# A change to a kernel

A Trainium2 kernel in Tile for eight cores. Each change is traced through the code before it is run; then its result is given, and at the end why.

## The inputs

From the reference program:

~~~python
kernel_name = 'mk_cond_resid_d2_seqx_r2_08221c'
~~~

The reference program's inputs, by name, type and shape, before any split over the cores:

~~~text
x: bfloat16 [4, 1024, 1024]
cond_2048: bfloat16 [4, 1024]
L0_cond_W_emb: bfloat16 [1024, 2048]
L0_cond_b_emb: bfloat16 [2048]
L0_cond_g_norm: bfloat16 [1024]
L0_cond_W_qkv: bfloat16 [1024, 3072]
L0_cond_g_q: bfloat16 [64]
L0_cond_g_k: bfloat16 [64]
L0_cond_W_out: bfloat16 [1024, 1024]
L1_cond_b: bfloat16 [1024]
~~~

## The kernel

This version passes the check below.

~~~python
import concourse.bass as bass
import concourse.tile as tile
from concourse import mybir
from concourse.libnrt import PhysicalAddress, get_dma_mask_from_physical, logical_to_physical_core_id
from concourse.masks import make_identity
BF = mybir.dt.bfloat16
F32 = mybir.dt.float32
A = mybir.AluOpType
AF = mybir.ActivationFunctionType
POOL = mybir.EngineType.Pool
SP = mybir.EngineType.SP
ALL = ("core_a", "core_b", "hbm")
PAIR = ("core_a", "core_b")
def input_shard_spec():
    return {
        "x": (PAIR, None, None),
        "L0_cond_W_emb": (None, ALL),
        "L0_cond_W_out": (None, "hbm"),
        "L1_cond_b": ("hbm",),
    }
def _target(arm, r):
    base = arm.logical - arm.logical % 8
    phys = logical_to_physical_core_id(base + r, arm.node_id_4)
    pa = PhysicalAddress.from_phys(phys, node_id=arm.node_id_4)
    return pa, get_dma_mask_from_physical(arm.pa.phys, phys)
def kernel(tc, ins, outs):
    nc = tc.nc
    x, cond = ins["x"], ins["cond_2048"]
    We, be = ins["L0_cond_W_emb"], ins["L0_cond_b_emb"]
    gn, Wqkv = ins["L0_cond_g_norm"], ins["L0_cond_W_qkv"]
    gq, gk = ins["L0_cond_g_q"], ins["L0_cond_g_k"]
    Wo, b1 = ins["L0_cond_W_out"], ins["L1_cond_b"]
    out = outs[0]
    pieces = [(0, 4), (512, 2), (768, 1), (896, 1)]
    gath = [nc.dram_tensor(f"gath{i}", [8, 128, n, 512], BF, kind="Internal") for i, (_, n) in enumerate(pieces)]
    qb = [(0, 512), (512, 256), (768, 256)]
    trips = [(0, 0, 4), (1, 0, 4), (2, 0, 3), (2, 3, 4)]
    pid = nc.partition_id()
    half = pid & 1
    ENG = mybir.EngineType
    with (
        tc.sbuf_pool(name="sb", bufs=1) as sb,
        tc.sbuf_pool(name="wk", bufs=2) as wk,
        tc.sbuf_pool(name="pt", bufs=3) as pt,
        tc.psum_pool(name="psS", bufs=2) as psS,
        tc.psum_pool(name="psA", bufs=4) as psA,
        tc.manual_schedule(engines={ENG.PE, ENG.Activation, ENG.DVE, ENG.Pool, ENG.SP}),
    ):
        ident = sb.tile([128, 128], BF, name="ident")
        rows = [sb.tile([128, 128], BF, name=f"rows{i}") for i in range(2)]
        We_s = sb.tile([128, 8, 256], BF, name="We_s")
        xt = [sb.tile([128, 1024], BF, name=f"xt{i}") for i in range(8)]
        W_s = [[sb.tile([128, 8, 256], BF, name=f"W{i}{j}") for j in range(2)] for i in range(2)]
        Wv = sb.tile([128, 8, 512], BF, name="Wv")
        Wo_s = [sb.tile([128, 4, 512], BF, name=f"Wo{i}") for i in range(2)]
        b1_s = sb.tile([128, 512], BF, name="b1_s")
        oT = [sb.tile([128, 4, n], BF, name=f"oT{i}") for i, (_, n) in enumerate(qb)]
        peer = [sb.tile([128, p1 - p0, qb[b][1]], BF, name=f"peer{i}") for i, (b, p0, p1) in enumerate(trips)]
        ssr = sb.tile([128, 8, 2], F32, name="ssr")
        ost = [sb.tile([128, n, 512], BF, name=f"ost{i}") for i, (_, n) in enumerate(pieces)]
        for t in rows:
            nc.vector.memset(t[:], 0.0)
        nc.scalar.dma_start(out=rows[0][0:32, :], in_=cond[:, :].rearrange("b (k c) -> (b k) c", c=128))
        nc.sync.dma_start(out=We_s[:], in_=We[:, :].rearrange("(k p) c -> p k c", p=128))
        nc.scalar.dma_start(out=rows[1][0:16, :], in_=be[:].rearrange("(r c) -> r c", c=128))
        nc.scalar.dma_start(out=rows[1][16:24, :], in_=gn[:].rearrange("(r c) -> r c", c=128))
        for w, g in enumerate((gq, gk)):
            nc.scalar.dma_start(
                out=rows[1][24 + w : 25 + w, :].rearrange("a (d c) -> a d c", d=2),
                in_=g[:].rearrange("(a d c) -> a d c", a=1, d=1).broadcast_to([1, 2, 64]),
            )
        nc.scalar.preload_act_table_set("natural_log_exp_and_others")
        xr = x[0, :, :].rearrange("(n p) d -> p n d", p=128)
        Wr = Wqkv[:, :].rearrange("(k p) c -> p k c", p=128)
        for i in range(4):
            nc.sync.dma_start(out=xt[i][:], in_=xr[:, i, :])
        for w in (1, 0):
            nc.sync.dma_start(out=W_s[w][0][:], in_=Wr[:, :, bass.ds(half * 512 + 1024 * w, 256)])
        for i in range(4, 8):
            nc.sync.dma_start(out=xt[i][:], in_=xr[:, i, :])
        nc.sync.dma_start(out=Wv[:], in_=Wr[:, :, bass.ds(half * 512 + 2048, 512)])
        for w in range(2):
            nc.sync.dma_start(out=W_s[w][1][:], in_=Wr[:, :, bass.ds(half * 512 + 1024 * w + 256, 256)])
        nc.sync.dma_start(
            out=Wo_s[0][:], in_=Wo[bass.ds(half * 512, 512), :].rearrange("(k p) c -> p k c", p=128)
        )
        nc.sync.dma_start(
            out=Wo_s[1][:], in_=Wo[bass.ds(512 - half * 512, 512), :].rearrange("(k p) c -> p k c", p=128)
        )
        nc.sync.dma_start(out=b1_s[:], in_=b1[:].rearrange("(a c) -> a c", a=1).broadcast_to([128, 512]))
        make_identity(nc, ident[:])
        e6 = sb.tile([128, 1], F32, name="e6")
        nc.vector.memset(e6[:], 1e-6)
        with tc.collective(
            replica_groups=[list(range(8))],
            shared_outs=[ssr[:], *[t[:] for t in peer], *[t[:, :, :, :] for t in gath]],
            sems=9,
        ) as cc:
            cps = psA.tile([128, 128], BF, name="cps", tag="acc")
            nc.tensor.transpose(cps[:], rows[0][:], ident[:])
            condT = sb.tile([128, 8, 4], BF, name="condT")
            nc.vector.tensor_copy(condT[:], cps[:, 0:32].rearrange("p (b k) -> p k b", b=4))
            eps = psA.tile([128, 2, 4], F32, name="eps", tag="acc")
            for c in range(2):
                for k in range(8):
                    nc.tensor.matmul(
                        eps[:, c, :],
                        We_s[:, k, 128 * c : 128 * c + 128],
                        condT[:, k, :],
                        start=(k == 0),
                        stop=(k == 7),
                    )
            ssm = sb.tile([128, 2, 4, 2], F32, name="ssm")
            nc.vector.tensor_copy(ssm[:], eps[:].unsqueeze(3).broadcast_to([128, 2, 4, 2]))
            inc = cc.remote_dma_broadcast_einops(
                ssr[:],
                ssm[:].rearrange("p c b d -> p c (b d)"),
                remote_sem=cc.sems[0],
                rearrange="R p c S -> S p R c",
            )
            cc.wait_inc(cc.sems[0], inc, acquire=[ssr[:]])
            ssx = sb.tile([128, 8], F32, name="ssx")
            rx = sb.tile([128, 8], F32, name="rx")
            xnT = sb.tile([128, 8, 1024], BF, name="xnT")
            dg = {}
            def x_stats(i):
                scr = wk.tile([128, 1024], BF, name="scr", tag=f"scr{i % 2}", bufs=1)
                if i % 2 == 0:
                    nc.scalar.activation(scr[:], xt[i][:], AF.Square, accum_out=ssx[:, i : i + 1])
                else:
                    nc.vector.scalar_tensor_tensor(
                        scr[:], xt[i][:], 1.0, xt[i][:], A.mult, A.mult, accum_out=ssx[:, i : i + 1]
                    )
            def x_rms(i):
                sl = slice(i, i + 1)
                nc.scalar.activation(rx[:, sl], ssx[:, sl], AF.Ln, scale=1.0 / 1024, bias=e6[:])
                nc.scalar.activation(rx[:, sl], rx[:, sl], AF.Exp, scale=-0.5)
                dg[i] = wk.tile([128, 128], BF, name=f"dg{i}", tag="dg", bufs=8)
                nc.vector.tensor_scalar(dg[i][:], ident[:], rx[:, sl], None, A.mult)
            def x_tr(ps, i, db):
                c = 128 * (i % 4)
                nc.tensor.matmul(
                    ps[:, c : c + 128], xt[i][:, 128 * db : 128 * db + 128], dg[i][:], start=True, stop=True
                )
            def x_mod(ps, th, db):
                dst = xnT[:, db, 512 * th : 512 * th + 512]
                if db % 2 == 0:
                    nc.vector.tensor_scalar(
                        dst, ps, s1[:, db : db + 1], ssb[:, 8 + db : 9 + db], A.mult, A.add
                    )
                else:
                    nc.scalar.activation(
                        dst, ps, AF.Identity, scale=s1[:, db : db + 1], bias=ssb[:, 8 + db : 9 + db]
                    )
            def x_banks(n):
                big = [psS.tile([128, 2, 512], F32, name="psxx", tag="S") for _ in range(2)]
                return [big[i // 2][:, i % 2, :] for i in range(4)] + [
                    psA.tile([128, 512], F32, name="psx", tag="acc")[:] for _ in range(n)
                ]
            for i in range(4):
                x_stats(i)
                if i:
                    x_rms(i - 1)
            x_rms(3)
            vps = psA.tile([128, 128], BF, name="vps", tag="acc")
            nc.tensor.transpose(vps[:], rows[1][:], ident[:])
            vec = sb.tile([128, 26], F32, name="vec")
            nc.vector.tensor_copy(vec[:], vps[:, 0:26])
            ssb = sb.tile([128, 16], F32, name="ssb")
            nc.vector.tensor_tensor(ssb[:], ssr[:].rearrange("p r c -> p (r c)"), vec[:, 0:16], A.add)
            s1 = sb.tile([128, 8], F32, name="s1")
            nc.vector.scalar_tensor_tensor(s1[:], ssb[:, 0:8], 1.0, vec[:, 16:24], A.add, A.mult)
            psx = x_banks(4)
            for i in range(4):
                for db in range(8):
                    x_tr(psx[db], i, db)
            for db in range(8):
                x_mod(psx[db], 0, db)
            msk = sb.tile([128, 4], BF, name="msk")
            gg = sb.tile([128, 1], F32, name="gg")
            g8 = sb.tile([128, 1], F32, name="g8")
            nc.gpsimd.tensor_tensor(gg[:], vec[:, 24:25], vec[:, 25:26], A.mult)
            nc.gpsimd.tensor_scalar(g8[:], gg[:], 0.125, None, A.mult)
            nc.gpsimd.tensor_tensor(gg[:], gg[:], gg[:], A.mult)
            nc.gpsimd.memset(msk[:], 0.0)
            for hh in range(2):
                sl = slice(64 * hh, 64 * hh + 64)
                nc.gpsimd.memset(msk[sl, hh : hh + 1], 1.0)
                nc.gpsimd.tensor_copy(msk[sl, 2 + hh : 3 + hh], gg[sl, :])
            V = sb.tile([128, 8, 8, 65], BF, name="V")
            nc.gpsimd.memset(V[:, :, :, 64:65], 1.0)
            xpT = sb.tile([128, 4, 1027], BF, name="xpT")
            nc.gpsimd.memset(xpT[:, :, 0:3], 0.0)
            dgc = sb.tile([128, 4, 4, 128], BF, name="dgc")
            wc = sb.tile([128, 4, 4], F32, name="wc")
            def late_consts(m):
                if m == 0:
                    nc.gpsimd.tensor_copy(wc[:], condT[:, bass.ds((nc.gpsimd.partition_id() & 1) * 4, 4), :])
                    nc.gpsimd.tensor_scalar(wc[:, :, 3:4], wc[:, :, 3:4], 1.0, None, A.add)
                for j in range(4):
                    nc.gpsimd.tensor_scalar(dgc[:, m, j, :], ident[:], wc[:, m, j : j + 1], None, A.mult)
                blk = Wo_s[0][:, m, 128 * m : 128 * m + 128]
                nc.gpsimd.tensor_tensor(blk, blk, ident[:], A.add)
            qT = [sb.tile([128, 1024], BF, name=f"qT{p}") for p in range(4)]
            kT = [sb.tile([128, 1024], BF, name=f"kT{p}") for p in range(4)]
            rk = sb.tile([128, 4, 8, 2], F32, name="rk")
            rq = sb.tile([128, 2, 4, 4, 2], BF, name="rq")
            G = sb.tile([128, 2, 4, 4, 2], F32, name="G")
            raw, sq, rb = {}, {}, {}
            def U(p, w, th, late=False):
                ps = psA.tile([128, 512], F32, name="psq", tag="acc")
                for k in range(8):
                    nc.tensor.matmul(
                        ps[:],
                        W_s[w][p // 2][:, k, 128 * (p % 2) : 128 * (p % 2) + 128],
                        xnT[:, k, 512 * th : 512 * th + 512],
                        start=(k == 0),
                        stop=(k == 7),
                    )
                def evac():
                    sq[p, w, th] = wk.tile([128, 512], BF, name="sq", tag="sq", bufs=4)
                    if w:
                        dst = kT[p][:, 512 * th : 512 * th + 512]
                    else:
                        raw[p, th] = wk.tile([128, 512], BF, name="raw", tag="raw", bufs=3)
                        dst = raw[p, th][:]
                    nc.scalar.activation(sq[p, w, th][:], ps[:], AF.Square)
                    nc.vector.tensor_copy(dst, ps[:])
                if late:
                    return evac
                evac()
            def NK(p, th):
                ssq = psA.tile([128, 4, 2], F32, name="ssk", tag="acc")
                for i in range(4):
                    nc.tensor.matmul(
                        ssq[:, i, :], sq[p, 1, th][:, 128 * i : 128 * i + 128], msk[:, 0:2], start=True, stop=True
                    )
                ln = wk.tile([128, 4, 2], F32, name="lnk", tag="ln")
                nc.scalar.activation(ln[:], ssq[:], AF.Ln, scale=1.0 / 64, bias=e6[:])
                nc.scalar.activation(rk[:, p, 4 * th : 4 * th + 4, :], ln[:], AF.Exp, scale=-0.5)
            def N1(p, th):
                ssq = psA.tile([128, 4, 4], F32, name="ssq", tag="acc")
                for i in range(4):
                    nc.tensor.matmul(
                        ssq[:, i, :], sq[p, 0, th][:, 128 * i : 128 * i + 128], msk[:], start=True, stop=True
                    )
                ln = wk.tile([128, 4, 2], F32, name="ln", tag="ln")
                nc.scalar.activation(ln[:], ssq[:, :, 0:2], AF.Ln, scale=1.0 / 64, bias=e6[:])
                nc.scalar.activation(rq[:, th, p, :, :], ln[:], AF.Exp, scale=-0.5)
                nc.vector.tensor_copy(G[:, th, p, :, :], ssq[:, :, 2:4])
                rb[p, th] = wk.tile([128, 4, 2, 64], BF, name="rb", tag="rb")
                nc.gpsimd.tensor_copy(
                    rb[p, th][:], rq[:, th, p, :, :].unsqueeze(3).broadcast_to([128, 4, 2, 64])
                )
            def N2(p, th):
                R = psA.tile([128, 512], F32, name="R", tag="acc")
                for i in range(4):
                    nc.tensor.matmul(
                        R[:, 128 * i : 128 * i + 128], rb[p, th][:, i, :, :], ident[:], start=True, stop=True
                    )
                nc.vector.scalar_tensor_tensor(
                    qT[p][:, 512 * th : 512 * th + 512], raw[p, th][:], g8[:], R[:], A.mult, A.mult
                )
            def VU(t):
                ps = psA.tile([128, 512], F32, name="psv", tag="acc")
                for k in range(8):
                    nc.tensor.matmul(
                        ps[:],
                        xnT[:, k, 128 * t : 128 * t + 128],
                        Wv[:, k, :],
                        start=(k == 0),
                        stop=(k == 7),
                    )
                nc.vector.tensor_copy(V[:, t, :, 0:64], ps[:].rearrange("p (h d) -> p h d", h=8))
            PT = {}
            def S(p, b):
                if b == 0:
                    PT[p] = pt.tile([128, 8, 2, 512], BF, name="PT", tag="PT")
                for kt in (2 * b, 2 * b + 1):
                    ps = psS.tile([128, 2, 512], F32, name="S", tag="S")
                    for hh in range(2):
                        sl = slice(64 * hh, 64 * hh + 64)
                        nc.tensor.matmul(
                            ps[:, hh, :], kT[p][sl, 128 * kt : 128 * kt + 128], qT[p][sl, 0:512], start=True, stop=True
                        )
                    for hh in range(2):
                        nc.scalar.activation(
                            PT[p][:, kt, hh, :], ps[:, hh, :], AF.Exp, scale=rk[:, p, kt, hh : hh + 1]
                        )
            def SQ(p, qq, b):
                if (p, qq) not in PT:
                    t = pt.tile([128, 2, 8, 2, 256], BF, name="PTq", tag="PT")
                    PT[p, qq], PT[p + 1, qq] = t[:, 0], t[:, 1]
                for kk in (4 * b, 4 * b + 2):
                    ps = psS.tile([128, 2, 2, 256], F32, name="S", tag="S")
                    for j in range(2):
                        for hh in range(2):
                            sl = slice(64 * hh, 64 * hh + 64)
                            nc.tensor.matmul(
                                ps[:, hh, j, :],
                                kT[p][sl, 128 * (kk + j) : 128 * (kk + j) + 128],
                                qT[p][sl, 512 + 256 * qq : 768 + 256 * qq],
                                start=True,
                                stop=True,
                            )
                    for j in range(2):
                        for hh in range(2):
                            nc.scalar.activation(
                                PT[p, qq][:, kk + j, hh, :],
                                ps[:, hh, j, :],
                                AF.Exp,
                                scale=rk[:, p, kk + j, hh : hh + 1],
                            )
            o_t = {}
            def PV(key, hh):
                p, n = (key, 4) if isinstance(key, int) else (key[0], 2)
                if hh == 0:
                    o_t[key] = wk.tile([128, 4, 128], BF, name="o", tag="o", bufs=3)
                o = o_t[key]
                ps = psA.tile([128, 4, 65], F32, name="pso", tag="acc")
                for a in range(n):
                    for kt in range(8):
                        nc.tensor.matmul(
                            ps[:, a, :],
                            PT[key][:, kt, hh, 128 * a : 128 * a + 128],
                            V[:, kt, 2 * p + hh, :],
                            start=(kt == 0),
                            stop=(kt == 7),
                        )
                rc = wk.tile([128, 4, 1], F32, name="rc", tag="rc")
                nc.vector.reciprocal(rc[:, 0:n, :], ps[:, 0:n, 64:65])
                nc.vector.tensor_tensor(
                    o[:, 0:n, 64 * hh : 64 * hh + 64],
                    ps[:, 0:n, 0:64],
                    rc[:, 0:n, :].broadcast_to([128, n, 64]),
                    A.mult,
                )
            def OT(key):
                p, n, b = (key, 4, 0) if isinstance(key, int) else (key[0], 2, 1 + key[1])
                tp = psA.tile([128, 512], BF, name="tp", tag="acc")
                for a in range(n):
                    nc.tensor.transpose(tp[:, 128 * a : 128 * a + 128], o_t[key][:, a, :], ident[:])
                nc.vector.tensor_copy(oT[b][:, p, :], tp[:, 0 : 128 * n])
            def send_o(i):
                b, p0, p1 = trips[i]
                for arm in tc.SwitchCoreId([POOL], n=128):
                    pa, mask = _target(arm, (arm.logical % 8) ^ 1)
                    cc.remote_dma(
                        peer[i][:],
                        oT[b][:, p0:p1, :],
                        remote_sem=cc.sems[1 + i],
                        pid=pa.pnc,
                        routing_id=pa.rid,
                        dma_engine_mask=mask,
                    )
                    cc.wait_inc(cc.sems[1 + i], bin(mask).count("1"), acquire=[peer[i][:]])
            ops = {}
            pe_half = nc.tensor.partition_id() & 1
            def OPa(b, m):
                t0, n = qb[b]
                ps = ops[b, m] = psA.tile([128, 512], F32, name="psu", tag="acc")
                ms = slice(128 * m, 128 * m + 128)
                for p in range(4):
                    nc.tensor.matmul(ps[:, 0:n], Wo_s[0][:, p, ms], oT[b][:, p, :], start=(p == 0), stop=False)
                for i in range(n // 128):
                    nc.tensor.matmul(
                        ps[:, 128 * i : 128 * i + 128],
                        xt[t0 // 128 + i][:, bass.ds(pe_half * 512 + 128 * m, 128)],
                        ident[:],
                        start=False,
                        stop=False,
                    )
            def OPb(i, m):
                b, p0, p1 = trips[i]
                t0, n = qb[b]
                ps = ops[b, m]
                ms = slice(128 * m, 128 * m + 128)
                for p in range(p0, p1):
                    nc.tensor.matmul(ps[:, 0:n], Wo_s[1][:, p, ms], peer[i][:, p - p0, :], start=False, stop=(p == 3))
                if p1 == 4:
                    nc.vector.tensor_copy(xpT[:, m, 3 + t0 : 3 + t0 + n], ps[:, 0:n])
            def OP(b, m):
                OPa(b, m)
                OPb(b, m)
            def CV(t):
                for pc, (r0, n) in enumerate(pieces):
                    if r0 <= 128 * t < r0 + 128 * n:
                        break
                i = t - r0 // 128
                ps = psA.tile([128, 512], F32, name="psc", tag="acc")
                t0 = 128 * t
                for m in range(4):
                    for j in range(4):
                        nc.tensor.matmul(
                            ps[:, 128 * m : 128 * m + 128],
                            xpT[:, m, t0 + j : t0 + j + 128],
                            dgc[:, m, j, :],
                            start=(j == 0),
                            stop=(j == 3),
                        )
                nc.vector.tensor_tensor(ost[pc][:, i, :], ps[:], b1_s[:], A.add)
            def send_out(pc):
                r0, n = pieces[pc]
                orows = out[:, r0 : r0 + 128 * n, :].rearrange("b (i p) (h c) -> b h p i c", p=128, h=2)
                sem = cc.sems[5 + pc]
                for arm in tc.SwitchCoreId([POOL, SP], n=128):
                    r = arm.logical % 8
                    if r:
                        pa, mask = _target(arm, 0)
                        cc.remote_dma(
                            gath[pc][r, :, :, :],
                            ost[pc][:],
                            remote_sem=sem,
                            pid=pa.pnc,
                            routing_id=pa.rid,
                            dma_engine_mask=mask,
                        )
                    else:
                        tot = sum(
                            bin(get_dma_mask_from_physical(_target(arm, k)[0].phys, arm.pa.phys)).count("1")
                            for k in range(1, 8)
                        )
                        nc.sync.dma_start(out=orows[0, 0], in_=ost[pc][:])
                        cc.wait_inc(sem, tot, acquire=[gath[pc][:, :, :, :]])
                        nc.sync.dma_start(out=orows[0, 1], in_=gath[pc][1, :, :, :])
                        for bb in range(1, 4):
                            if n == 1:
                                nc.sync.dma_start(
                                    out=out[bb, r0 : r0 + 128, :].rearrange("p (h c) -> p h c", h=2),
                                    in_=gath[pc][2 * bb : 2 * bb + 2, :, 0, :].rearrange("h p c -> p h c"),
                                )
                            else:
                                for h in range(2):
                                    nc.sync.dma_start(out=orows[bb, h], in_=gath[pc][2 * bb + h, :, :, :])
            e1 = U(0, 1, 0, True)
            e2 = U(0, 0, 0, True)
            e3 = U(1, 1, 0, True)
            x_stats(4)
            x_stats(5)
            e1()
            x_stats(6)
            x_stats(7)
            e2()
            for i in range(4, 8):
                x_rms(i)
            e3()
            psx = x_banks(0)
            for db in range(4):
                for i in range(4, 8):
                    x_tr(psx[db], i, db)
                x_mod(psx[db], 1, db)
            NK(0, 0)
            N1(0, 0)
            for db in range(4, 8):
                ps = psA.tile([128, 512], F32, name="psx", tag="acc")
                for i in range(4, 8):
                    x_tr(ps, i, db)
                x_mod(ps[:], 1, db)
            N2(0, 0)
            U(1, 0, 0)
            S(0, 0); U(0, 1, 1)
            S(0, 1); VU(0); NK(0, 1); NK(1, 0)
            S(0, 2); VU(1); N1(1, 0)
            S(0, 3); VU(2); N2(1, 0); VU(3); U(1, 1, 1)
            S(1, 0); VU(4); NK(1, 1); U(2, 0, 0)
            late_consts(0)
            S(1, 1); VU(5); U(2, 1, 0); N1(2, 0)
            late_consts(1)
            S(1, 2); VU(6); U(2, 1, 1); N2(2, 0); NK(2, 0)
            S(1, 3); VU(7); NK(2, 1)
            S(2, 0); U(3, 0, 0); PV(0, 0)
            late_consts(2)
            S(2, 1); U(3, 1, 0); N1(3, 0); PV(0, 1)
            late_consts(3)
            S(2, 2); U(3, 1, 1); N2(3, 0); NK(3, 0); OT(0)
            S(2, 3); PV(1, 0); NK(3, 1)
            S(3, 0); PV(1, 1); U(0, 0, 1)
            S(3, 1); PV(2, 0); OT(1); U(1, 0, 1); N1(0, 1)
            S(3, 2); PV(2, 1); N1(1, 1); N2(0, 1)
            S(3, 3); OT(2); N2(1, 1)
            SQ(0, 0, 0); PV(3, 0)
            SQ(0, 0, 1); PV(3, 1); U(2, 0, 1); OT(3)
            send_o(0)
            SQ(1, 0, 0); U(3, 0, 1); N1(2, 1)
            SQ(1, 0, 1); PV((0, 0), 0); PV((0, 0), 1); N2(2, 1); N1(3, 1)
            SQ(2, 0, 0); OP(0, 0); OT((0, 0)); N2(3, 1)
            SQ(2, 0, 1); PV((1, 0), 0); PV((1, 0), 1); OP(0, 1)
            SQ(3, 0, 0); OT((1, 0)); OP(0, 2)
            SQ(3, 0, 1); PV((2, 0), 0); PV((2, 0), 1); OP(0, 3)
            SQ(0, 1, 0); OT((2, 0)); CV(0); CV(1)
            SQ(0, 1, 1); PV((3, 0), 0); PV((3, 0), 1); CV(2); OT((3, 0))
            send_o(1)
            SQ(1, 1, 0); CV(3)
            send_out(0)
            SQ(1, 1, 1); PV((0, 1), 0); PV((0, 1), 1); OP(1, 0)
            SQ(2, 1, 0); OT((0, 1)); OP(1, 1)
            SQ(2, 1, 1); PV((1, 1), 0); PV((1, 1), 1); OP(1, 2)
            SQ(3, 1, 0); OT((1, 1)); OP(1, 3); CV(4)
            SQ(3, 1, 1); PV((2, 1), 0); PV((2, 1), 1); CV(5); OT((2, 1))
            send_out(1)
            send_o(2)
            PV((3, 1), 0); PV((3, 1), 1)
            OT((3, 1))
            send_o(3)
            for m in range(4):
                OPa(2, m)
            for m in range(4):
                OPb(2, m)
            for m in range(4):
                OPb(3, m)
            CV(6)
            send_out(2)
            CV(7)
            send_out(3)
~~~

## The check

Each version is built for the chip and then run in the instruction-level simulator with its race detector on. The run must end, and the outputs must be finite and agree with the reference within bounds. A version can fail by a data race, a semaphore race, a deadlock, NaN or inf, wrong values, a read of memory that it has not written, or a refusal by the build. The simulator fills memory that was never written with NaN and refuses most reads of bytes that still belong to an earlier tile. Tile gives a tile its slot at its first write; tiles of one tag take their slots in the order in which the code first writes them, while other ready work may be reordered; a deadlock over slots is found when the kernel is built.

## Change 1, to the kernel above

~~~diff
--- before.py
+++ after.py
@@ -31,17 +31,17 @@
     gq, gk = ins["L0_cond_g_q"], ins["L0_cond_g_k"]
     Wo, b1 = ins["L0_cond_W_out"], ins["L1_cond_b"]
     out = outs[0]
-    pieces = [(0, 4), (512, 2), (768, 1), (896, 1)]
+    pieces = [(0, 2), (256, 2), (512, 2), (768, 1), (896, 1)]
     gath = [nc.dram_tensor(f"gath{i}", [8, 128, n, 512], BF, kind="Internal") for i, (_, n) in enumerate(pieces)]
-    qb = [(0, 512), (512, 256), (768, 256)]
-    trips = [(0, 0, 4), (1, 0, 4), (2, 0, 3), (2, 3, 4)]
+    qb = [(256 * i, 256) for i in range(4)]
+    trips = [(0, 0, 4), (1, 0, 4), (2, 0, 4), (3, 0, 3), (3, 3, 4)]
     pid = nc.partition_id()
     half = pid & 1
     ENG = mybir.EngineType
     with (
         tc.sbuf_pool(name="sb", bufs=1) as sb,
         tc.sbuf_pool(name="wk", bufs=2) as wk,
-        tc.sbuf_pool(name="pt", bufs=3) as pt,
+        tc.sbuf_pool(name="pt", bufs=6) as pt,
         tc.psum_pool(name="psS", bufs=2) as psS,
         tc.psum_pool(name="psA", bufs=4) as psA,
         tc.manual_schedule(engines={ENG.PE, ENG.Activation, ENG.DVE, ENG.Pool, ENG.SP}),
@@ -94,7 +94,7 @@
         with tc.collective(
             replica_groups=[list(range(8))],
             shared_outs=[ssr[:], *[t[:] for t in peer], *[t[:, :, :, :] for t in gath]],
-            sems=9,
+            sems=11,
         ) as cc:
             cps = psA.tile([128, 128], BF, name="cps", tag="acc")
             nc.tensor.transpose(cps[:], rows[0][:], ident[:])
@@ -273,24 +273,9 @@
                     )
                 nc.vector.tensor_copy(V[:, t, :, 0:64], ps[:].rearrange("p (h d) -> p h d", h=8))
             PT = {}
-            def S(p, b):
+            def SQ(p, qq, b):
                 if b == 0:
-                    PT[p] = pt.tile([128, 8, 2, 512], BF, name="PT", tag="PT")
-                for kt in (2 * b, 2 * b + 1):
-                    ps = psS.tile([128, 2, 512], F32, name="S", tag="S")
-                    for hh in range(2):
-                        sl = slice(64 * hh, 64 * hh + 64)
-                        nc.tensor.matmul(
-                            ps[:, hh, :], kT[p][sl, 128 * kt : 128 * kt + 128], qT[p][sl, 0:512], start=True, stop=True
-                        )
-                    for hh in range(2):
-                        nc.scalar.activation(
-                            PT[p][:, kt, hh, :], ps[:, hh, :], AF.Exp, scale=rk[:, p, kt, hh : hh + 1]
-                        )
-            def SQ(p, qq, b):
-                if (p, qq) not in PT:
-                    t = pt.tile([128, 2, 8, 2, 256], BF, name="PTq", tag="PT")
-                    PT[p, qq], PT[p + 1, qq] = t[:, 0], t[:, 1]
+                    PT[p, qq] = pt.tile([128, 8, 2, 256], BF, name="PT", tag="PT")
                 for kk in (4 * b, 4 * b + 2):
                     ps = psS.tile([128, 2, 2, 256], F32, name="S", tag="S")
                     for j in range(2):
@@ -299,7 +284,7 @@
                             nc.tensor.matmul(
                                 ps[:, hh, j, :],
                                 kT[p][sl, 128 * (kk + j) : 128 * (kk + j) + 128],
-                                qT[p][sl, 512 + 256 * qq : 768 + 256 * qq],
+                                qT[p][sl, 256 * qq : 256 * qq + 256],
                                 start=True,
                                 stop=True,
                             )
@@ -312,12 +297,12 @@
                                 scale=rk[:, p, kk + j, hh : hh + 1],
                             )
             o_t = {}
-            def PV(key, hh):
-                p, n = (key, 4) if isinstance(key, int) else (key[0], 2)
+            def PV(p, qq, hh):
+                key, n = (p, qq), 2
                 if hh == 0:
-                    o_t[key] = wk.tile([128, 4, 128], BF, name="o", tag="o", bufs=3)
+                    o_t[key] = wk.tile([128, 2, 128], BF, name="o", tag="o", bufs=4)
                 o = o_t[key]
-                ps = psA.tile([128, 4, 65], F32, name="pso", tag="acc")
+                ps = psA.tile([128, 2, 65], F32, name="pso", tag="acc")
                 for a in range(n):
                     for kt in range(8):
                         nc.tensor.matmul(
@@ -327,20 +312,20 @@
                             start=(kt == 0),
                             stop=(kt == 7),
                         )
-                rc = wk.tile([128, 4, 1], F32, name="rc", tag="rc")
-                nc.vector.reciprocal(rc[:, 0:n, :], ps[:, 0:n, 64:65])
+                rc = wk.tile([128, 2, 1], F32, name="rc", tag="rc")
+                nc.vector.reciprocal(rc[:], ps[:, :, 64:65])
                 nc.vector.tensor_tensor(
-                    o[:, 0:n, 64 * hh : 64 * hh + 64],
-                    ps[:, 0:n, 0:64],
-                    rc[:, 0:n, :].broadcast_to([128, n, 64]),
+                    o[:, :, 64 * hh : 64 * hh + 64],
+                    ps[:, :, 0:64],
+                    rc[:].broadcast_to([128, 2, 64]),
                     A.mult,
                 )
-            def OT(key):
-                p, n, b = (key, 4, 0) if isinstance(key, int) else (key[0], 2, 1 + key[1])
-                tp = psA.tile([128, 512], BF, name="tp", tag="acc")
+            def OT(p, qq):
+                n = 2
+                tp = psA.tile([128, 256], BF, name="tp", tag="acc")
                 for a in range(n):
-                    nc.tensor.transpose(tp[:, 128 * a : 128 * a + 128], o_t[key][:, a, :], ident[:])
-                nc.vector.tensor_copy(oT[b][:, p, :], tp[:, 0 : 128 * n])
+                    nc.tensor.transpose(tp[:, 128 * a : 128 * a + 128], o_t[p, qq][:, a, :], ident[:])
+                nc.vector.tensor_copy(oT[qq][:, p, :], tp[:])
             def send_o(i):
                 b, p0, p1 = trips[i]
                 for arm in tc.SwitchCoreId([POOL], n=128):
@@ -356,11 +341,11 @@
                     cc.wait_inc(cc.sems[1 + i], bin(mask).count("1"), acquire=[peer[i][:]])
             ops = {}
             pe_half = nc.tensor.partition_id() & 1
-            def OPa(b, m):
+            def OPa(b, m, np=4):
                 t0, n = qb[b]
                 ps = ops[b, m] = psA.tile([128, 512], F32, name="psu", tag="acc")
                 ms = slice(128 * m, 128 * m + 128)
-                for p in range(4):
+                for p in range(np):
                     nc.tensor.matmul(ps[:, 0:n], Wo_s[0][:, p, ms], oT[b][:, p, :], start=(p == 0), stop=False)
                 for i in range(n // 128):
                     nc.tensor.matmul(
@@ -379,6 +364,11 @@
                     nc.tensor.matmul(ps[:, 0:n], Wo_s[1][:, p, ms], peer[i][:, p - p0, :], start=False, stop=(p == 3))
                 if p1 == 4:
                     nc.vector.tensor_copy(xpT[:, m, 3 + t0 : 3 + t0 + n], ps[:, 0:n])
+            def OPc(b, m):
+                n = qb[b][1]
+                nc.tensor.matmul(
+                    ops[b, m][:, 0:n], Wo_s[0][:, 3, 128 * m : 128 * m + 128], oT[b][:, 3, :], start=False, stop=False
+                )
             def OP(b, m):
                 OPa(b, m)
                 OPb(b, m)
@@ -402,7 +392,7 @@
             def send_out(pc):
                 r0, n = pieces[pc]
                 orows = out[:, r0 : r0 + 128 * n, :].rearrange("b (i p) (h c) -> b h p i c", p=128, h=2)
-                sem = cc.sems[5 + pc]
+                sem = cc.sems[6 + pc]
                 for arm in tc.SwitchCoreId([POOL, SP], n=128):
                     r = arm.logical % 8
                     if r:
@@ -458,57 +448,66 @@
                 x_mod(ps[:], 1, db)
             N2(0, 0)
             U(1, 0, 0)
-            S(0, 0); U(0, 1, 1)
-            S(0, 1); VU(0); NK(0, 1); NK(1, 0)
-            S(0, 2); VU(1); N1(1, 0)
-            S(0, 3); VU(2); N2(1, 0); VU(3); U(1, 1, 1)
-            S(1, 0); VU(4); NK(1, 1); U(2, 0, 0)
+            SQ(0, 0, 0); U(0, 1, 1); VU(0); NK(0, 1); NK(1, 0); N1(1, 0)
+            SQ(0, 0, 1); U(1, 1, 1); VU(1); N2(1, 0)
+            SQ(1, 0, 0); U(2, 1, 0); VU(2); NK(1, 1)
+            SQ(1, 0, 1); U(2, 0, 0); VU(3); NK(2, 0); N1(2, 0); U(2, 1, 1); N2(2, 0)
             late_consts(0)
-            S(1, 1); VU(5); U(2, 1, 0); N1(2, 0)
+            SQ(2, 0, 0); U(3, 1, 0); VU(4); NK(2, 1)
+            SQ(2, 0, 1); U(3, 0, 0); VU(5); NK(3, 0); N1(3, 0); U(3, 1, 1); N2(3, 0)
             late_consts(1)
-            S(1, 2); VU(6); U(2, 1, 1); N2(2, 0); NK(2, 0)
-            S(1, 3); VU(7); NK(2, 1)
-            S(2, 0); U(3, 0, 0); PV(0, 0)
+            SQ(3, 0, 0); VU(6); NK(3, 1)
+            SQ(3, 0, 1); VU(7)
             late_consts(2)
-            S(2, 1); U(3, 1, 0); N1(3, 0); PV(0, 1)
             late_consts(3)
-            S(2, 2); U(3, 1, 1); N2(3, 0); NK(3, 0); OT(0)
-            S(2, 3); PV(1, 0); NK(3, 1)
-            S(3, 0); PV(1, 1); U(0, 0, 1)
-            S(3, 1); PV(2, 0); OT(1); U(1, 0, 1); N1(0, 1)
-            S(3, 2); PV(2, 1); N1(1, 1); N2(0, 1)
-            S(3, 3); OT(2); N2(1, 1)
-            SQ(0, 0, 0); PV(3, 0)
-            SQ(0, 0, 1); PV(3, 1); U(2, 0, 1); OT(3)
+            def PVs(p, qq):
+                PV(p, qq, 0)
+                PV(p, qq, 1)
+            SQ(0, 1, 0); PVs(0, 0)
+            SQ(0, 1, 1); PVs(1, 0); OT(0, 0)
+            SQ(1, 1, 0); PVs(2, 0); OT(1, 0)
+            SQ(1, 1, 1); PVs(3, 0); OT(2, 0); OT(3, 0)
             send_o(0)
-            SQ(1, 0, 0); U(3, 0, 1); N1(2, 1)
-            SQ(1, 0, 1); PV((0, 0), 0); PV((0, 0), 1); N2(2, 1); N1(3, 1)
-            SQ(2, 0, 0); OP(0, 0); OT((0, 0)); N2(3, 1)
-            SQ(2, 0, 1); PV((1, 0), 0); PV((1, 0), 1); OP(0, 1)
-            SQ(3, 0, 0); OT((1, 0)); OP(0, 2)
-            SQ(3, 0, 1); PV((2, 0), 0); PV((2, 0), 1); OP(0, 3)
-            SQ(0, 1, 0); OT((2, 0)); CV(0); CV(1)
-            SQ(0, 1, 1); PV((3, 0), 0); PV((3, 0), 1); CV(2); OT((3, 0))
+            SQ(2, 1, 0); U(0, 0, 1)
+            SQ(2, 1, 1); U(1, 0, 1); N1(0, 1)
+            SQ(3, 1, 0); PVs(0, 1); OP(0, 0); N2(0, 1); N1(1, 1); OT(0, 1)
+            SQ(3, 1, 1); PVs(1, 1); OP(0, 1); OT(1, 1); N2(1, 1)
+            SQ(0, 2, 0); OP(0, 2); OP(0, 3); PVs(2, 1)
+            SQ(0, 2, 1); PVs(3, 1); CV(0); OT(2, 1); OT(3, 1)
             send_o(1)
-            SQ(1, 1, 0); CV(3)
+            SQ(1, 2, 0); CV(1)
             send_out(0)
-            SQ(1, 1, 1); PV((0, 1), 0); PV((0, 1), 1); OP(1, 0)
-            SQ(2, 1, 0); OT((0, 1)); OP(1, 1)
-            SQ(2, 1, 1); PV((1, 1), 0); PV((1, 1), 1); OP(1, 2)
-            SQ(3, 1, 0); OT((1, 1)); OP(1, 3); CV(4)
-            SQ(3, 1, 1); PV((2, 1), 0); PV((2, 1), 1); CV(5); OT((2, 1))
+            SQ(1, 2, 1); U(2, 0, 1)
+            U(3, 0, 1); N1(2, 1); PVs(0, 2); OT(0, 2); N2(2, 1); N1(3, 1)
+            SQ(2, 2, 0); OP(1, 0); OP(1, 1); N2(3, 1)
+            SQ(2, 2, 1); PVs(1, 2); OP(1, 2); OT(1, 2)
+            SQ(3, 2, 0); OP(1, 3); CV(2)
+            SQ(3, 2, 1); PVs(2, 2); CV(3); OT(2, 2)
             send_out(1)
+            SQ(0, 3, 0); PVs(3, 2); OT(3, 2)
             send_o(2)
-            PV((3, 1), 0); PV((3, 1), 1)
-            OT((3, 1))
+            SQ(0, 3, 1)
+            SQ(1, 3, 0); PVs(0, 3); OP(2, 0); OT(0, 3)
+            SQ(1, 3, 1); OP(2, 1); OP(2, 2)
+            SQ(2, 3, 0); PVs(1, 3); OP(2, 3); OT(1, 3)
+            SQ(2, 3, 1); CV(4); CV(5)
+            send_out(2)
+            SQ(3, 3, 0); PVs(2, 3); OT(2, 3)
             send_o(3)
+            SQ(3, 3, 1)
+            for m in range(2):
+                OPa(3, m, 3)
+            PVs(3, 3)
+            OT(3, 3)
+            send_o(4)
+            for m in range(2, 4):
+                OPa(3, m, 3)
             for m in range(4):
-                OPa(2, m)
+                OPc(3, m)
+                OPb(3, m)
             for m in range(4):
-                OPb(2, m)
-            for m in range(4):
-                OPb(3, m)
+                OPb(4, m)
             CV(6)
-            send_out(2)
+            send_out(3)
             CV(7)
-            send_out(3)
+            send_out(4)
~~~

### Trace

1. Hunks in order.
- `pieces` grows to five, so there are five `gath` and `ost` tiles. `qb` becomes four blocks of 256 columns, and `trips` has five entries. `pt` goes from bufs 3 to 6, and `sems` from 9 to 11.
- `S` is removed. `SQ` makes one `[128, 8, 2, 256]` tile per (p, qq) and reads `qT` at `256*qq`.
- `PV` and `OT` take (p, qq). `o` is `[128, 2, 128]` with bufs 4, `pso` is `[128, 2, 65]`, and `tp` is `[128, 256]`.
- `OPa` gains `np`, and `OPc` is new. `send_out` uses `cc.sems[6 + pc]`.
- The main schedule is rewritten.

2. Semaphores. `cc.sems[0]` carries the first broadcast. `send_o(i)` uses `1 + i` for i = 0..4, so 1..5. `send_out(pc)` uses `6 + pc` for pc = 0..4, so 6..10. That is eleven, matching `sems=11`. Each send is called once, so no index carries two waits.

3. Shapes and space, per partition. The PT tag was 3 × 16 KiB and is now 6 × 8 KiB, both 48 KiB. `oT` stays 8 KiB, `peer` is 2 + 2 + 2 + 1.5 + 0.5 = 8 KiB as before, and `ost` stays 8 KiB. The `o` tag falls from 3 KiB to 2 KiB, and `rc` shrinks. PSUM stays at 2 × 2 banks for `S` plus 4 banks for `acc`, eight in all. Nothing grows.

4. Does each `SQ` find its keys, queries and scales written?
- SQ(0,0,0) reads key tiles 0..3, from e1, NK(0,0) and N2(0,0). SQ(0,0,1) needs the second half: U(0,1,1) and NK(0,1) stand on the line before.
- SQ(1,0,0) has e3, NK(1,0), N2(1,0). SQ(1,0,1) has U(1,1,1) and NK(1,1).
- SQ(2,0,0) has U(2,1,0), NK(2,0), N2(2,0); SQ(2,0,1) has U(2,1,1) and NK(2,1).
- SQ(3,0,0) has U(3,1,0), NK(3,0), N2(3,0); SQ(3,0,1) has U(3,1,1) and NK(3,1).
- For qq = 1, columns 256..511 come from the same `N2(p, 0)`.
- For qq = 2, N2(0,1) and N2(1,1) precede SQ(0,2,0). N2(2,1) precedes SQ(2,2,0), and N2(3,1) stands on that line, ahead of SQ(3,2,0).
All writers come first.

5. V, output blocks and convolution. VU(0)..VU(7) all precede PVs(0,0). `OP(b, m)` for b = 0..2 uses trip b, whose block is b. `late_consts(0..3)` precedes OP(0,0), so `dgc` and the identity added to `Wo_s[0]` are in place. CV(1) reads `xpT` columns 128..258, that is tokens up to 255, all in block 0. CV(2) follows OP(1,3), CV(4) follows OP(2,3), and CV(6) follows `OPb(4, m)`. The first three `late` calls move relative to Pool's other work without losing an input.

6. Accumulation of block 3. `OPa(3, m, 3)` issues p = 0 with start, then p = 1, 2, then two `xt` products on columns 0..127 and 128..255. `OPc` adds own p = 3. `OPb(3, m)` uses trip (3, 0, 3) and adds peer p = 0..2 without evacuating, since `p1` is 3. `OPb(4, m)` adds p = 3 through `peer[4][:, 0]`, with stop, and copies out. All eight products and the residual appear once. The Trainium skill's PSUM page says `first_mm` clears a whole bank's bits over the written quadrants. Is another start issued into that bank meanwhile? Each `psu` tile fills a bank and is held, so no. In `PV`, a = 1 starts only after a = 0 has its eight products, so clearing its bits costs nothing.

7. Rotating tags.
- `sq` (4): after e1..e3 three are live; NK(0,0) and N1(0,0) free two, U(1,0,0) and U(0,1,1) bring it to three, then it drains. Later trips hold at most two.
- `raw` (3): at most two live, in the second half. `rb` (2): each N2 follows its N1 with at most one other N1 between.
- PT (6): (0,0)..(3,0) are live when SQ(0,1,0) makes five, and PVs(0,0) then frees one. The last trips hold fewer.
- `o` (4): at most two or three, as PVs(2,0) precedes OT(1,0) and PVs(3,0) precedes OT(2,0).
Frees always precede the need.

8. The `acc` tag at the tail. OPa(3,0) and OPa(3,1) take two of four slots and keep them until `OPb(4, m)`. PVs(3,3) then needs two `pso` slots and OT(3,3) one `tp`. Must `tp` take the oldest slot, held by OPa(3,0)? If slots went strictly round, that would be a cycle: OPb(4,0) needs send_o(4), which needs OT(3,3). The allocator is described as taking slots from a free pool. The `pso` slots come free after the reciprocal and multiply on VectorE, so `tp` gets one of them. After it, OPa(3,2) and OPa(3,3) take the two remaining free slots. OPc and OPb allocate nothing. The four evacuations precede CV(6). It closes on free-pool allocation; earlier code releases `acc` roughly in order and so does not exercise this.

9. Pool and cross-core order. `send_o(i)` issues the remote copy, then waits in the same arm. Now N1(0,1) and its `rb` copy follow the wait of send_o(0). The partner's send_o(0) needs only its own work through OT(3,0), so no cycle arises. send_out(0) on core 0 waits for seven cores whose CV(1) needs trip 0 only; their Pool arms pass send_o(1), which core 0 issues before its own send_out(0). send_out(1) precedes send_o(2): CV(3) needs trip 1, already sent. send_out(2) precedes send_o(3): CV(5) needs trip 2, already sent. Thus even a core 0 Pool held in that arm closes no cycle.

10. Overlap on `oT[3]`. send_o(3) reads p = 0..2 while OT(3,3) writes p = 3; the byte ranges are disjoint, and `peer[3]` and `peer[4]` are separate tiles. For the two-row piece (0, 2), `n` is 2, so the per-h branch copies `[128, 2, 512]` on both sides.

11. Weighing. No fault is established. The riskiest place is `tp` in OT(3,3) while two `psu` tiles are held; the release of `pso` after its VectorE reads, with slots from a free pool, closes it. The remaining chance of failure is a slot deadlock at the build. The forecast is a pass.

Verdict before the run: it passes the check (chance of passing: 81 in 100).

### Result

The version passed the check.

## Why change 1 passed

A near version read memory that it had not written, or went out of bounds:

~~~text
concourse.bass_interp.WorkerFailure: Worker process crashed during simulation: 3 (exit code 1), 4 (exit code 1), 5 (exit code 1), 6 (exit code 1), 7 (exit code 1), 8 (exit code 1)
Worker 3 raised RuntimeError: Attempt to read data for sbuf tensor oT3_141 (id: 29) accessed memory that's uninitialized
(The other workers' errors are in this exception's `raised`, and on stderr.)
~~~

From that version to this one:

~~~diff
--- before.py
+++ after.py
@@ -342,9 +342,9 @@
             ops = {}
             pe_half = nc.tensor.partition_id() & 1
-            def OPa(b, m):
+            def OPa(b, m, np=4):
                 t0, n = qb[b]
                 ps = ops[b, m] = psA.tile([128, 512], F32, name="psu", tag="acc")
                 ms = slice(128 * m, 128 * m + 128)
-                for p in range(4):
+                for p in range(np):
                     nc.tensor.matmul(ps[:, 0:n], Wo_s[0][:, p, ms], oT[b][:, p, :], start=(p == 0), stop=False)
                 for i in range(n // 128):
@@ -365,4 +365,9 @@
                 if p1 == 4:
                     nc.vector.tensor_copy(xpT[:, m, 3 + t0 : 3 + t0 + n], ps[:, 0:n])
+            def OPc(b, m):
+                n = qb[b][1]
+                nc.tensor.matmul(
+                    ops[b, m][:, 0:n], Wo_s[0][:, 3, 128 * m : 128 * m + 128], oT[b][:, 3, :], start=False, stop=False
+                )
             def OP(b, m):
                 OPa(b, m)
@@ -492,11 +497,12 @@
             SQ(3, 3, 1)
             for m in range(2):
-                OPa(3, m)
+                OPa(3, m, 3)
             PVs(3, 3)
             OT(3, 3)
             send_o(4)
             for m in range(2, 4):
-                OPa(3, m)
+                OPa(3, m, 3)
             for m in range(4):
+                OPc(3, m)
                 OPb(3, m)
             for m in range(4):
~~~

The riskiest spot is `oT[3][:, 3, :]`, whose only writer is the `tensor_copy` in `OT(3, 3)`. The new tail issues `OPa(3, m, 3)` for m 0 and 1 before `PVs(3, 3)` and `OT(3, 3)`. With `np` = 3 its loop `for p in range(np)` reads only p 0, 1 and 2, which `OT(0, 3)`, `OT(1, 3)` and `OT(2, 3)` wrote earlier. `OPc(3, m)` adds own p = 3 after `OT(3, 3)`, still with `start=False`, so the sum keeps its eight products.

The near version called `OPa(3, m)` there with `range(4)`. Its p = 3 matmul read bytes that no earlier instruction had written. The message names `oT3_141` and "uninitialized", and the lines that differ are this `np` limit, `OPc` and its calls. The rule comes from how Tile orders work (dependencies follow accesses as traced, so a read waits for no writer that comes later) and from the check, which rejects unwritten memory.

Before the change, `OT((3, 1))` stood ahead of the first `OPa(2, m)`, which protected the four-product loop. `send_o(3)` reads `oT[3]` p 0 to 2 through trip `(3, 0, 3)`, also written by then.

On a chip. No chip run of this version is shown, and a pass in the simulator leaves that open.

The trace in hindsight. The forecast was right, and step 6 counted the split sum correctly: own 3 + 1 and peer 3 + 1 products, with one start. No step asked whether own p = 3 is written before `OPc` reads it, the point the near version failed on; step 10 noted only disjoint bytes.

Step 9 is false where it says "then waits in the same arm" and that the `rb` copy follows "the wait of send_o(0)": `cc.wait_inc` by default executes nothing and holds no engine; later accesses of `peer[i]` wait. Its no-cycle finding stands.

Step 8 rested on free-pool slots; the build settles that doubt.

To carry over. When an accumulation is moved ahead of the producer of one of its slices, check each loop trip's operand against the line that writes it, and that the postponed product is added once, after that write, without a new start.
